# A change to a kernel

A Trainium2 kernel in raw Bass for eight cores. Each change is traced through the code before it is run; then its result is given, and at the end why.

## The inputs

From the reference program:

~~~python
kernel_name = 'mk_sandwich_d1_jaxref_1024_b5df21'
~~~

The reference program's inputs, by name, type and shape, before any split over the cores:

~~~text
L0_attn_x: float32 [4, 4096, 1024]
L0_attn_w_qkv: float32 [3072, 1024]
L0_attn_b_qkv: float32 [3072]
L0_attn_w_out: float32 [1024, 1024]
L0_attn_b_out: float32 [1024]
L0_attn_omega: float32 [2, 16, 64, 32]
L0_attn_quad_nodes: float32 [2]
L0_attn_quad_weights: float32 [2]
L0_ffn_rail_maker: float32 [4, 64, 16, 16]
L0_ffn_rail_up_proj: float32 [4, 64, 64, 16]
L0_ffn_w_cproj: float32 [1024, 16384]
~~~

## The kernel

This version passes the check below. Parts that the changes do not touch are left out, as marked.

~~~python
import numpy as np
from collections import Counter
from contextlib import ExitStack
import concourse.bass as bass
import concourse.mybir as mybir
from concourse.bass_utils import run_bass_kernel_spmd
F32 = mybir.dt.float32
BF16 = mybir.dt.bfloat16
AF = mybir.ActivationFunctionType
ALU = mybir.AluOpType
AP = bass.AP
B, T, DM = 4, 4096, 1024
NOWN = 2048
DB = 8
# ... lines 15 to 20 left out
NB, NC = 16, 8
NT = 16
NG = 16
STR = [(g, tb) for tb in range(4) for g in range(2)] + [(g, tb) for g in range(2, NG) for tb in range(4)]
# ... lines 25 to 38 stand in the diff
HEADS = ((0, 6), (6, 12), (12, 16))
def p_order(b):
    if b < 0:
        return []
    if b == 0:
        return ([("TX", 0, 0), ("TX", 0, 1)] + [("K", 0, i) for i in range(4)]
                + [("TX", 1, 0), ("TX", 1, 1)] + [("K", 1, i) for i in range(4)]
                + [("V", 0, 0), ("V", 0, 1), ("V", 1, 0), ("V", 1, 1), ("V", 0, 2), ("V", 0, 3)]
                + [("TX", 2, 0), ("V", 1, 2), ("TX", 2, 1), ("V", 1, 3)])
# ... lines 48 to 50 left out
    own, inner, z_in = NC <= b < NB, a >= NC, z >= NC
    if b < NC:
        return ([("K", b, i) for i in range(4)] + [("V", b, j) for j in range(3)]
                + [("TX", b + 1, 0), ("V", b, 3), ("TX", b + 1, 1)])
# ... lines 55 to 102 left out
    own, inner = NC <= b < NB, a >= NC
# ... lines 104 to 119 left out
    return o
P_USE = [u for b in range(-1, NB + 1) for u in p_order(b)]
# ... lines 122 to 127 stand in the diff
    return 4 * b + j + 1
def nk_count(b, h):
    return 2 * b + h + 1 if b < NC else NC + b + 1
def build_nc():
# ... lines 132 to 134 left out
    x_own = dram_in("x_own", (NOWN, DM))
    x_carry = dram_in("x_carry", (NOWN, DM))
    cscale = dram_in("cscale", (128, 1))
    wqkvT = dram_in("wqkvT", (DM, 3 * DM))
    bqkv_c = dram_in("bqkv_c", (128, 16))
    bvo_row = dram_in("bvo_row", (1, 2 * DM))
    woutT = dram_in("woutT", (DM, DM))
# ... lines 142 to 157 left out
    with es:
# ... lines 159 to 168 left out
        biasrows = sb("biasrows", (2, 2 * DM), BF16)
        ones2 = sb("ones2", (2, 128), BF16)
# ... lines 171 to 200 left out
        S = {s: es.enter_context(nc.semaphore("sem_" + s)) for s in SEMS}
        with nc.psum_tensor("psS", [128, 512], F32) as psS, \
             nc.psum_tensor("psX", [128, 1024], F32) as psX, \
             nc.psum_tensor("psF0", [128, 512], F32) as psF0, \
             nc.psum_tensor("psF1", [128, 512], F32) as psF1, \
             nc.psum_tensor("psP0", [128, 512], F32) as psP0, \
             nc.psum_tensor("psP1", [128, 512], F32) as psP1, \
             nc.psum_tensor("psP2", [128, 512], F32) as psP2:
            psF, psP = [psF0, psF1], [psP0, psP1, psP2]
        with nc.psum_tensor("ps_below", [128, 5 * 512], F32), \
             nc.psum_tensor("psPt0", [128, 1024], BF16) as psPt0, \
             nc.psum_tensor("psPt1", [128, 1024], BF16) as psPt1, \
             nc.psum_tensor("psPt2", [128, 1024], BF16) as psPt2:
            psPt = [psPt0, psPt1, psPt2]
# ... lines 215 to 217 left out
        def sba(n, shp, dt):
            return es_attn.enter_context(nc.sbuf_tensor(n, list(shp), dt))
        wk_bf = sba("wk_bf", (128, DB * 1024), BF16)
        wv_bf = sba("wv_bf", (128, DB * 1024), BF16)
        wq_bf = sba("wq_bf", (128, DB * 1024), BF16)
# ... lines 223 to 228 stand in the diff
        va = [sba("va0", (128, 2 * 1056), BF16), sba("va1", (128, 2 * 1056), BF16)]
        kT = [sba("kT0", (128, 2048), BF16), sba("kT1", (128, 2048), BF16)]
        pk = sba("pk", (128, 1024), F32)
        eK = sba("eK", (128, 1024), BF16)
        sK = sba("sK", (128, 1024), BF16)
        S_sb = sba("S_sb", (128, 8 * 132), BF16)
# ... lines 235 to 244 left out
        kf = sbo("kf", (128, 2048), BF16)
        ctx = [sbo("ctx0", (128, DM), BF16), sbo("ctx1", (128, DM), BF16)]
        ctxT = [sbo("ctxT0", (128, DM), BF16), sbo("ctxT1", (128, DM), BF16)]
# ... lines 248 to 264 left out
        def tensor_program(t):
            n = Counter()
            heldP, heldF = {}, {}
            def p_bank(use, freed, count):
                assert P_USE[n["P"]] == use
                n["P"] += 1
                k = P_BANK[use]
                if k in heldP:
                    t.wait_ge(S[heldP[k][0]], heldP[k][1])
                heldP[k] = (freed, count)
                return k
            def f_bank(use, freed, count):
# ... lines 277 to 281 left out
                heldF[k] = (freed, count)
                return psF[k]
            def turn(bank, src):
                for db in range(DB):
                    m = t.transpose(psPt[bank][:, db * 128:(db + 1) * 128],
# ... lines 287 to 302 stand in the diff
                bank = p_bank(("TL", 0, k), "a_tl", k + 1)
                t.wait_ge(S["v_lt"], k + 1)
                turn(bank, lnt[k % 2]).then_inc(S["p_tl"], 1)
            def proj(k, w, b, i, jj):
                for db in range(DB):
                    c = db * 1024 + (2 * i + jj) * 128
                    m = t.matmul(psP[k][:, jj * 256:(jj + 1) * 256], w[:, c:c + 128],
                                 AP(xT[b % 2], db * 128, [[2048, 128], [1024, 2], [1, 128]]),
                                 start=(db == 0), stop=(db == DB - 1))
                return m
            def proj_k(b, i, jj):
# ... lines 314 to 323 stand in the diff
                        t.wait_ge(S["dwk1"], 16)
                m = proj(P_BANK["K", b, i], wk_bf, b, i, jj)
                if jj:
                    m.then_inc(S["p_k"], 1)
            def proj_q(b, i, jj):
                if jj == 0:
                    p_bank(("Q", b, i), "a_zq", 4 * (b - NC) + i + 1)
                    if b == NC and i == 0:
                        t.wait_ge(S["dwq"], 16)
                m = proj(P_BANK["Q", b, i], wq_bf, b, i, jj)
                if jj:
                    m.then_inc(S["p_q"], 1)
# ... lines 336 to 355 stand in the diff
                for hf in halves:
                    for tt in range(2):
                        for q in range(4):
                            sc, c = (4 * hf + q) * 256 + tt * 128, 16 * hf + 8 * tt + 2 * q
                            m = t.matmul(ps[:, c:c + 2], sq[:, sc:sc + 128], sel2_bf[:, :],
                                         start=True, stop=True)
                m.then_inc(S["p_nk"], 1)
            def om_k(b, u):
                h, tt = u // 2, u % 2
                ps = f_bank(("MK", b, u), "v_znk", 4 * b + u + 1)
                t.wait_ge(S["a_zk"], 4 * b + 2 * h + 2)
                for q in range(4):
                    jb = 4 * h + q
                    m = t.matmul(ps[:, q * 128:(q + 1) * 128],
# ... lines 370 to 372 left out
            def norm_q(b):
                ps = f_bank(("NQ", b, 0), "v_nq", b - NC + 1)
                t.wait_ge(S["a_sqq"], 2 * (b - NC) + 2)
# ... lines 376 to 380 left out
                m.then_inc(S["p_nq"], 1)
# ... lines 382 to 387 left out
            def spread_q(a, i):
                ps = f_bank(("BQ", a, i), "v_znq", 4 * (a - NC) + i + 1)
                t.wait_ge(S["a_rnq"], a - NC + 1)
                spread(ps, rnQ, i).then_inc(S["p_bq"], 1)
            def om(ps, zn, i):
                for jj in range(2):
                    jb = 2 * i + jj
                    c = (i % 2) * 512 + jj * 256
                    m = t.matmul(ps[:, jj * 256:(jj + 1) * 256], omega_bf[:, jb * 128:(jb + 1) * 128],
                                 zn[:, c:c + 256], start=True, stop=True)
                return m
            def om_q(a, i):
                ps = f_bank(("MQ", a, i), "a_fq", 4 * (a - NC) + i + 1)
                t.wait_ge(S["v_znq"], 4 * (a - NC) + i + 1)
# ... lines 402 to 408 stand in the diff
                    for hh in range(2):
                        kw = {} if hh == 0 else {"tile_position": (0, 64)}
                        kc = c * 1024 + p * 128 + hh * 64
                        vc = c * 1056 + (2 * p + hh) * 66
                        m = t.matmul(psS[hh * 64:hh * 64 + 64, p * 64:p * 64 + 64],
                                     kT[a % 2][:, kc:kc + 64], va[a % 2][:, vc:vc + 64],
                                     start=(a == 0 and c == 0 and p == 0), stop=True,
                                     skip_group_check=True, **kw)
                m.then_inc(S["p_S"], 1)
            def key_sums(a, c, chunks):
                n["ks"] += 1
                ps = f_bank(("KS", a, c), "v_ks", n["ks"])
                t.wait_ge(S["v_fk"], 2 * a + 2)
                for p in range(8):
                    for cc in chunks:
                        kc = cc * 1024 + p * 128
                        m = t.matmul(ps[:, p:p + 1], kT[a % 2][:, kc:kc + 128], onec[:, :],
                                     start=(cc == chunks[0]), stop=(cc == chunks[-1]))
                m.then_inc(S["p_ks"], 1)
            def scores(a, c, h):
                k = 4 * (a - NC) + 2 * c + h
# ... lines 430 to 436 stand in the diff
                    for hh in range(2):
                        kw = {} if hh == 0 else {"tile_position": (64, 0)}
                        m = t.matmul(psX[:, hh * 512 + pp * 128:hh * 512 + pp * 128 + 128],
                                     kf[hh * 64:hh * 64 + 64, k0:k0 + 128],
                                     qf[hh * 64:hh * 64 + 64, s0:s0 + 128],
                                     start=True, stop=True, **kw)
                m.then_inc(S["p_x"], 1)
            def context(a, c, g):
                u = 6 * (a - NC) + 3 * c + g
                ps = psP[p_bank(("C", a, 3 * c + g), "v_ctx", u + 1)]
                t.wait_ge(S["v_A"], 4 * (a - NC) + 2 * c + (1 if g == 0 else 2))
                t.wait_ge(S["a_S"], 1 + 2 * (a - NC) + c)
                t.wait_ge(S["v_ks"], NC + 2 * (a - NC) + c)
                h0, h1 = HEADS[g]
                for p in range(h0 // 2, h1 // 2):
                    o = (2 * p - h0) * 65
                    t.matmul(ps[:, o:o + 130], qf[:, p * 256 + c * 128:p * 256 + c * 128 + 128],
                             AP(S_sb, p * 132, [[1056, 128], [66, 2], [1, 65]]), start=True, stop=False)
                    for e in range(2):
                        ca = (p // 4) * 1024 + e * 512 + (p % 4) * 128
                        vc = c * 1056 + (2 * p + e) * 66
                        m = t.matmul(ps[:, o + 65 * e:o + 65 * e + 65], Am[:, ca:ca + 128],
                                     va[a % 2][:, vc:vc + 65], start=False, stop=(e == 1))
                m.then_inc(S["p_c"], 1)
            def outp(a, j, part):
# ... lines 462 to 470 stand in the diff
                             wout_bf[:, db * 1024 + oh * 512:db * 1024 + oh * 512 + 512],
                             start=(db == 0), stop=False)
                if part:
                    t.matmul(ps[:, :], ones2[:, :], biasrows[:, 1024 + oh * 512:1536 + oh * 512],
                             start=False, stop=True).then_inc(S["p_o"], 1)
            def rails_build(r):
                if r:
                    t.wait_ge(S["v_rb"], r)
                else:
                    t.wait_ge(S["drt"], 32)
# ... lines 481 to 490 left out
            t.wait_ge(S["deye"], 16)
# ... lines 492 to 497 left out
            t.wait_ge(S["dcst"], 16 * 2)
# ... lines 499 to 570 left out
            t.wait_ge(S["dcs2"], 16 * 4)
            for b in range(NC, NB):
                a, z = b - 1, b - 2
                inner, z_in = a >= NC, z >= NC
# ... lines 575 to 725 left out
            def late_tl(k):
                t.wait_ge(S["a_ge"], n["ra"])
                t.wait_ge(S["v_lt"], k + 1)
                turn(0, lnt[k % 2]).then_inc(S["p_tl"], 1)
                n["tl"] = k + 1
            def c_proj(T):
# ... lines 732 to 737 left out
                for cc in range(8):
                    if tt == 0 and cc % 4 == 0:
                        t.wait_ge(S["a_ge"], 2 * st + cc // 4 + 1)
                    for oh in range(2):
                        c = (T % 2) * 1024 + oh * 512
                        m = t.matmul(psB[:, c:c + 512],
                                     hb[st % 3][:, cc * 512 + tt * 128:cc * 512 + tt * 128 + 128],
                                     wcb[grp % 2][:, cc * 1024 + oh * 512:cc * 1024 + oh * 512 + 512],
                                     start=(cc == 0), stop=(cc == 7))
                m.then_inc(S["p_cp"], 1)
# ... lines 748 to 754 stand in the diff
            n["tl"] = NA
            rails_batch(0)
# ... lines 757 to 763 left out
        def vector_program(v):
# ... lines 765 to 779 left out
            def tx(b, tt):
                v.wait_ge(S["p_tx"], 2 * b + tt + 1)
                if b >= 2:
# ... lines 783 to 799 stand in the diff
                v.tensor_scalar(nrmK[:, c], psF[F_BANK["NK", b, h]][:, c],
                                1e-24, NSCALE, op0=ALU.max, op1=ALU.mult).then_inc(S["v_nk"], 1)
            def norm_q(b):
                v.wait_ge(S["p_nq"], b - NC + 1)
                v.tensor_scalar(nrmQ[:, :], psF[F_BANK["NQ", b, 0]][:, 0:256], 1e-24, NSCALE,
                                op0=ALU.max, op1=ALU.mult).then_inc(S["v_nq"], 1)
# ... lines 806 to 816 left out
            def zn_q(a, i):
                u = 4 * (a - NC) + i
                v.wait_ge(S["p_bq"], u + 1)
                if u >= 2:
                    v.wait_ge(S["p_mq"], u - 1)
                v.tensor_tensor(znQ[:, (i % 2) * 512:(i % 2) * 512 + 512], zQ[:, i * 512:i * 512 + 512],
                                psF[F_BANK["BQ", a, i]][:, :], op=ALU.mult).then_inc(S["v_znq"], 1)
            def feat_k(b, h):
                v.wait_ge(S["a_fk"], 2 * b + h + 1)
                if h == 0 and b >= 2:
                    v.wait_ge(S["p_S"], 2 * (b - 1))
                    v.wait_ge(S["p_ks"], b - 1 if b - 2 < NC else NC + 2 * (b - 1 - NC))
                v.tensor_scalar(eK[:, :], eK[:, :], E20, EM20, op0=ALU.min, op1=ALU.max)
                v.drain()
                v.tensor_tensor(AP(kT[b % 2], h * 512, [[2048, 128], [1024, 2], [1, 512]]),
                                AP(sK, 0, [[1024, 128], [512, 2], [1, 512]]),
                                AP(eK, 0, [[1024, 128], [512, 2], [1, 512]]),
                                op=ALU.mult).then_inc(S["v_fk"], 1)
            def feat_q(a, i):
                v.wait_ge(S["a_fq"], 4 * (a - NC) + i + 1)
                if a > NC and i == 0:
                    v.wait_ge(S["p_c"], 6 * (a - NC))
                e = eQ[:, (i % 2) * 512:(i % 2) * 512 + 512]
                s = sQ[:, (i % 2) * 512:(i % 2) * 512 + 512]
                v.tensor_scalar(e, e, E20, EM20, op0=ALU.min, op1=ALU.max)
                v.drain()
                v.tensor_tensor(qf[:, i * 512:i * 512 + 512], s, e,
                                op=ALU.mult).then_inc(S["v_fq"], 1)
            def key_sums(a, c, k):
                v.wait_ge(S["p_ks"], k)
# ... lines 847 to 849 left out
                v.tensor_copy(AP(S_sb, 64 * 1056 + 130, [[1056, 64], [132, 8]]),
                              kc_run[64:128, :]).then_inc(S["v_ks"], 1)
            def mask(a, c, h):
                k = 4 * (a - NC) + 2 * c + h
                v.wait_ge(S["p_x"], k + 1)
                if k >= 2:
                    v.wait_ge(S["p_c"], 6 * (a - NC) + 3 * (c - 1) + (2 if h == 0 else 3))
                v.tensor_tensor(AP(Am, h * 1024, [[2048, 128], [128, 8], [1, 128]]),
                                AP(psX, 0, [[1024, 128], [128, 8], [1, 128]]),
                                AP(tri_bf, 0, [[128, 128], [0, 8], [1, 128]]),
                                op=ALU.mult).then_inc(S["v_A"], 1)
            def context(a, c, g):
# ... lines 862 to 864 left out
                ps = psP[P_BANK["C", a, 3 * c + g]]
                v.wait_ge(S["p_c"], u + 1)
                if a > NC and g == 0:
                    v.wait_ge(S["p_tc"], 2 * (a - 1 - NC) + c + 1)
# ... lines 869 to 872 left out
                v.tensor_tensor(AP(ctx[c], h0 * 64, [[DM, 128], [64, nh], [1, 64]]),
                                AP(ps, 0, [[512, 128], [65, nh], [1, 64]]),
                                AP(dnm, 6, [[12, 128], [1, nh], [0, 64]]),
                                op=ALU.mult).then_inc(S["v_ctx"], 1)
            def o_stats(a, j):
                hh, oh = 4 * (a - NC) + j, j % 2
                k = hh // 2
                v.wait_ge(S["a_o"], hh + 1)
                if oh == 0 and k:
                    v.drain()
                v.bn_stats(st2[:, 6 * oh:6 * oh + 6], ao[oh][:, :]).then_inc(S["v_sh"], 1)
                if oh:
                    v.drain()
                    v.bn_aggr(mv2[:, 2 * k:2 * k + 2], st2[:, 0:12]).then_inc(S["v_s2"], 1)
            def out_resid(k):
                r = k % 2
                v.wait_ge(S["a_r2"], k + 1)
                v.wait_ge(S["dai%d" % r], 16 * (k // 2 + 1))
                v.wait_ge(S["dxt%d" % r], 16 * (k // 2 + 1))
                v.scalar_tensor_tensor(xt[r][:, :], ai[r][:, :], rs2[:, NT + k:NT + k + 1], xt[r][:, :],
                                       op0=ALU.mult, op1=ALU.add).then_inc(S["v_x1"], 1)
                v.tensor_tensor(cm2[:, k:k + 1], mv2[:, 2 * k:2 * k + 1], rs2[:, NT + k:NT + k + 1],
                                op=ALU.mult)
            def out_stats(k):
                v.drain()
                stats(mv3[:, 2 * (k % 2):2 * (k % 2) + 2], xt[k % 2], k % 2).then_inc(S["v_s3"], 1)
            def out_norm(k):
                tt = k % 2
                v.wait_ge(S["a_r3"], k + 1)
                if k >= 2:
                    v.wait_ge(S["p_tl"], k - 1)
                v.tensor_scalar(lnt[tt][:, :], xt[k % 2][:, :], mv3[:, 2 * tt:2 * tt + 1],
                                rs3[:, 2 + tt:3 + tt], op0=ALU.subtract,
                                op1=ALU.mult).then_inc(S["v_lt"], 1)
# ... lines 907 to 926 left out
            v.wait_ge(S["din"], 16 * 3)
# ... lines 928 to 934 left out
            v.wait_ge(S["dbf"], 16)
            v.wait_ge(S["a_hi"], 1)
# ... lines 937 to 947 left out
            tx(1, 0)
            zn_k(0, 1)
            tx(1, 1)
            for vv in va:
# ... lines 952 to 954 left out
            feat_k(0, 0)
# ... lines 956 to 958 left out
            feat_k(0, 1)
            zn_k(1, 0)
            zn_k(1, 1)
            ln1_stats(2, 0)
            ln1_stats(2, 1)
# ... lines 964 to 975 stand in the diff
                ln1_stats(b + 1, 0)
                ln1_stats(b + 1, 1)
                norm_k(b, 0, (0,))
# ... lines 979 to 993 stand in the diff
                a, z = b - 1, b - 2
                inner, nxt, z_in = a >= NC, b + 1 < NB, z >= NC
# ... lines 996 to 1008 stand in the diff
                    feat_q(a, 0)
                    zn_q(a, 2)
                    feat_q(a, 1)
                    zn_q(a, 3)
                if z_in:
# ... lines 1014 to 1016 left out
                if inner:
                    feat_q(a, 2)
                if z_in:
# ... lines 1020 to 1035 stand in the diff
                    mask(a, 1, 0)
                    context(a, 0, 1)
# ... lines 1038 to 1045 left out
                    out_resid(k)
                if inner:
# ... lines 1048 to 1055 stand in the diff
                if inner:
                    context(a, 1, 0)
# ... lines 1058 to 1060 left out
                    key_sums(a, 1, ks + 2)
                norm_q(b)
# ... lines 1063 to 1073 stand in the diff
            feat_q(a, 1)
            zn_q(a, 3)
            mask(a, 0, 0)
            o_stats(z, 2)
            feat_q(a, 2)
            feat_q(a, 3)
# ... lines 1080 to 1083 left out
            mask(a, 1, 0)
            context(a, 0, 1)
# ... lines 1086 to 1096 stand in the diff
            for j in range(4):
                o_stats(a, j)
            out_norm(6)
            out_norm(7)
            def add_x1(tile, h0, h1):
# ... lines 1102 to 1105 left out
                v.tensor_tensor(oacc[:, c + h0:c + h1], oacc[:, c + h0:c + h1], x1t[r][:, h0:h1],
                                op=ALU.add).then_inc(S["v_fin"], 1)
# ... lines 1108 to 1113 left out
            for T in range(NSTR * 4):
# ... lines 1115 to 1137 left out
                else:
                    v.tensor_tensor(acc, acc, part, op=ALU.add).then_inc(S["v_oa"], 1)
# ... lines 1140 to 1154 left out
        def scalar_program(a_):
            a = a_
            def rstd(ready, count, var, tmp, out, done, eps=EPS):
                a.wait_ge(S[ready], count)
                a.activation(tmp, var, AF.Ln, bias=EPS)
                a.drain()
                a.activation(out, tmp, AF.Exp, scale=-0.5).then_inc(S[done], 1)
            def ln1_rstd(b):
                rstd("v_st1", 2 * b + 2, AP(mv1, 1, [[4, 128], [2, 2]]), rs1[:, 0:2], rs1[:, 2:4], "a_rs1")
            def evict(z, ps, i, col):
                for jj in range(2):
                    c = i * 512 + jj * 256
                    m = a.activation(z[:, c:c + 256], ps[:, jj * 256:jj * 256 + 256], AF.Identity,
                                     bias=bqkv_sb[:, col + 2 * i + jj:col + 1 + 2 * i + jj])
# ... lines 1169 to 1177 stand in the diff
                    a.wait_ge(S["p_mk"], 4 * (b - 1) + 2 * (i // 2) + 2)
                evict(zK, psP[P_BANK["K", b, i]], i, 8).then_inc(S["a_zk"], 1)
            def evict_q(b, i):
                a.wait_ge(S["p_q"], 4 * (b - NC) + i + 1)
                if b > NC:
                    a.wait_ge(S["v_znq"], 4 * (b - NC - 1) + i + 1)
                evict(zQ, psP[P_BANK["Q", b, i]], i, 0).then_inc(S["a_zq"], 1)
            def square_k(b, j):
                a.drain()
                if b > NC:
                    a.wait_ge(S["p_nq"], b - NC)
# ... lines 1189 to 1192 left out
            def square_q(b, j):
                a.drain()
                a.wait_ge(S["p_nk"], nk_count(b, 0))
                a.activation(sq[:, j * 1024:j * 1024 + 1024], zQ[:, j * 1024:j * 1024 + 1024],
                             AF.Square).then_inc(S["a_sqq"], 1)
# ... lines 1198 to 1204 left out
            def inv_q(b):
                a.wait_ge(S["v_nq"], b - NC + 1)
                a.activation(nrmQ[:, :], nrmQ[:, :], AF.Ln)
                a.drain()
                a.activation(rnQ[:, :], nrmQ[:, :], AF.Exp, scale=-0.5,
                             bias=cst_b[:, 2:3]).then_inc(S["a_rnq"], 1)
            def feat_k(b, h):
                a.wait_ge(S["v_znk"], 4 * b + 2 * h + 2)
                if b or h:
                    a.wait_ge(S["v_fk"], 2 * b + h)
                w = 9 if b < NC else 6
                for r in range(2):
                    e, q, x = (AP(y, 32 * r, [[1024, 128], [64, 16], [1, 32]]) for y in (eK, sK, pk))
                    a.activation(e, x, AF.Exp, bias=svecs[:, 4 + r:5 + r], scale=svecs[:, 1 + r:2 + r])
                    m = a.activation(q, x, AF.Square, scale=svecs[:, w + 1 + r:w + 2 + r])
                m.then_inc(S["a_fk"], 1)
            def feat_q(q, i):
                u = 4 * (q - NC) + i
                r = slice((i % 2) * 512, (i % 2) * 512 + 512)
                a.wait_ge(S["p_mq"], u + 1)
                if u >= 2:
                    a.wait_ge(S["v_fq"], u - 1)
                ps = psF[F_BANK["MQ", q, i]]
# ... lines 1228 to 1239 stand in the diff
                       AP(psS, 0, [[512, 64], [64, 8], [1, 64]]))
                a.copy(AP(S_sb, 64 * 1056 + 66, [[1056, 64], [132, 8], [1, 64]]),
                       AP(psS, 64 * 512, [[512, 64], [64, 8], [1, 64]])).then_inc(S["a_S"], 1)
            def evict_o(q, j):
                hh, oh = 4 * (q - NC) + j, j % 2
                a.wait_ge(S["p_o"], hh + 1)
                if hh >= 2:
                    a.wait_ge(S["v_sh"], hh - 1)
                    a.wait_ge(S["dao%d" % oh], 16 * (hh // 2))
                a.copy(ao[oh][:, :], psP[P_BANK["O", q, j]][:, :]).then_inc(S["a_o"], 1)
            def rstd2(k):
                rstd("v_s2", k + 1, mv2[:, 2 * k + 1:2 * k + 2], rs2[:, k:k + 1],
                     rs2[:, NT + k:NT + k + 1], "a_r2")
            def rstd3(k):
                tt = k % 2
                rstd("v_s3", k + 1, mv3[:, 2 * tt + 1:2 * tt + 2], rs3[:, tt:tt + 1],
                     rs3[:, 2 + tt:3 + tt], "a_r3")
            def rstd3_two(k):
                a.wait_ge(S["v_s3"], k + 2)
                a.activation(rs3[:, 0:2], AP(mv3, 1, [[4, 128], [2, 2]]), AF.Ln, bias=EPS)
                a.drain()
                a.activation(rs3[:, 2:4], rs3[:, 0:2], AF.Exp, scale=-0.5).then_inc(S["a_r3"], 2)
            def tl(k):
                a.wait_ge(S["p_tl"], k + 1)
                if k < 4:
                    if k:
                        a.wait_ge(S["dl3"], 16 * k)
                    a.copy(stg[:, :], psPt[P_BANK["TL", 0, k]][:, :]).then_inc(S["a_tl"], 1)
                else:
                    bank = P_BANK["TL", 0, k] if k < NA else 0
                    if k == 4:
                        a.wait_ge(S["p_v"], 4 * NB)
                    a.copy(l3[k // 4][:, (k % 4) * 1024:(k % 4) * 1024 + 1024],
                           psPt[bank][:, :]).then_inc(S["a_tl"], 1)
# ... lines 1274 to 1284 left out
            a.wait_ge(S["dbf"], 16)
            a.copy(biasrows[0:1, :], bvo_f[:, :]).then_inc(S["a_hi"], 1)
# ... lines 1287 to 1305 left out
            feat_k(0, 0)
# ... lines 1307 to 1309 left out
            feat_k(0, 1)
            evict_k(1, 3)
# ... lines 1312 to 1328 stand in the diff
                square_k(b, 0)
                ln1_rstd(b + 1)
                evict_k(b, 2)
# ... lines 1332 to 1350 stand in the diff
                evict_k(b, 2)
                if inner:
                    feat_q(q, 1)
                if z_in:
                    evict_o(z, 2)
                evict_k(b, 3)
                square_k(b, 1)
                if inner:
# ... lines 1359 to 1374 stand in the diff
                    tl(k - 1)
                feat_k(b, 1)
# ... lines 1377 to 1381 left out
                evict_q(b, 1)
                square_q(b, 0)
# ... lines 1384 to 1389 stand in the diff
                square_q(b, 1)
                if k >= 0:
# ... lines 1392 to 1395 left out
                    evict_o(q, 1)
                inv_q(b)
# ... lines 1398 to 1403 stand in the diff
            feat_q(q, 2)
            evict_o(z, 3)
            feat_q(q, 3)
# ... lines 1407 to 1414 stand in the diff
            evict_o(q, 3)
            rstd2(NT - 1)
            gelu(0)
            gelu(1)
            def last_rstd(tile):
# ... lines 1420 to 1424 left out
                a.activation(rsf[:, r:r + 1], smf[:, 8 + r:9 + r], AF.Ln, bias=EPS, scale=1.0 / DM)
# ... lines 1426 to 1450 left out
        def sync_program(s):
            for tt in range(2):
                s.dma_start(xl[tt][:, :], tok(x_carry, tt)).then_inc(S["dxl%d" % tt], 16)
            for sbuf, dr in ((qnw_sb, qnw_col), (bqkv_sb, bqkv_c), (cscale_sb, cscale)):
                s.dma_start(sbuf[:, :], dr[:, :]).then_inc(S["din"], 16)
# ... lines 1456 to 1460 left out
            def spill(a, j):
                hh, oh = 4 * (a - NC) + j, j % 2
                s.wait_ge(S["a_o"], hh + 1)
                s.dma_start(AP(ao_dr, (hh // 2) * 128 * DM + oh * 512, [[DM, 128], [1, 512]]),
                            ao[oh][:, :]).then_inc(S["dao%d" % oh], 16)
# ... lines 1466 to 1471 stand in the diff
                if b - 2 >= NC:
                    spill(b - 2, 2)
# ... lines 1474 to 1483 left out
            s.wait_ge(S["p_v"], 4 * NB)
# ... lines 1485 to 1488 left out
            s.wait_ge(S["v_lt"], NT)
# ... lines 1490 to 1506 left out
        def gpsimd_program(g):
# ... lines 1508 to 1510 left out
            g.dma_start(eye_bf[:, :], c_eye[:, :]).then_inc(S["deye"], 16)
# ... lines 1512 to 1515 left out
            for sbuf, dr in ((sel2_bf, c_sel2), (omega_bf, omega_bd)):
                g.dma_start(sbuf[:, :], dr[:, :]).then_inc(S["dcst"], 16)
# ... lines 1518 to 1521 left out
            for sbuf, dr in ((tri_bf, c_tri), (diagmask_bf, c_diagmask), (selN_bf, c_selN),
                             (selT_bf, c_selT)):
                g.dma_start(sbuf[:, :], dr[:, :]).then_inc(S["dcs2"], 16)
            g.wait_ge(S["dlo"], 16)
            g.dma_start(rmt_bf[:, :], rmt[:, :]).then_inc(S["drt"], 16)
            g.dma_start(rut_bf[:, :], rut[:, :]).then_inc(S["drt"], 16)
            dst, src = wpart(wq_bf, 0, 0, 8)
            g.dma_start(dst, src).then_inc(S["dwq"], 16)
            g.dma_start(AP(wout_bf, 0, [[DB * 1024, 128], [1024, 8], [1, 1024]]),
                        AP(woutT, 0, [[1024, 128], [128 * 1024, 8], [1, 1024]])
                        ).then_inc(S["dwo"], 16)
# ... lines 1533 to 1536 left out
            def tile_in(k):
                r = k % 2
                if k >= 2:
                    g.wait_ge(S["v_x1"], k - 1)
# ... lines 1541 to 1543 left out
                if k >= 2:
                    g.wait_ge(S["dx1%d" % r], 16 * (k // 2))
                    g.wait_ge(S["v_lt"], k - 1)
                g.dma_start(xt[r][:, :], tok(x_own, k)).then_inc(S["dxt%d" % r], 16)
            def tile_out(k):
                g.wait_ge(S["v_x1"], k + 1)
# ... lines 1550 to 1556 left out
            for k in range(NA):
                tile_out(k)
                if k == 5:
                    g.wait_ge(S["p_q"], 4 * NC)
# ... lines 1561 to 1588 left out
def stage_inputs(L0_attn_x, L0_attn_w_qkv, L0_attn_b_qkv, L0_attn_w_out,
# ... lines 1590 to 1596 left out
    bvo_row = np.ascontiguousarray(np.concatenate(
# ... lines 1598 to 1664 left out
~~~

## The check

Each version is built for the chip and then run in the instruction-level simulator with its race detector on. The run must end, and the outputs must be finite and agree with the reference within bounds. A version can fail by a data race, a semaphore race, a deadlock, NaN or inf, wrong values, a read of memory that it has not written, or a refusal by the build. The simulator fills memory that was never written with NaN and refuses most reads of bytes that still belong to an earlier tile. The race detector takes semaphore waits and drains, with what follows from them, as order. Queue order serves between TensorE's matmuls and transposes, except in the row-tile case below; on another engine it does not order a compute instruction's write after an earlier compute instruction's read, whatever the distance. It also counts as data races, when nothing orders them, two engines on one PSUM bank and 32-partition quadrant, reads included; two matmuls from different row tiles of one tiling mode into one bank and quadrant; and two Pool instructions in which different Q7 cores both read or both write the same 16 partitions, the cores being counted from each operand's start partition. A wait on an engine's compute instruction covers its earlier compute instructions. Most reads of SBUF or PSUM bytes last written under another tensor's name are refused, padding included.

## Change 1, to the kernel above

~~~diff
--- before.py
+++ after.py
@@ -25,14 +25,14 @@
 NSTR = len(STR)
 NA = 6
 SEMS = (
-    "din", "deye", "dcst", "dcs2", "dwk0", "dwk1", "dwv0", "dwv1", "dwq", "dwo", "drt", "dbf", "dlo",
+    "din", "deye", "dcst", "dcs2", "dwk0", "dwk1", "dwv0", "dwv1", "dwq", "dwo", "drt", "dbf", "dbv", "dlo",
     "dxl0", "dxl1", "dao0", "dao1", "dai0", "dai1", "dxt0", "dxt1", "dx10", "dx11", "dl3",
     "dwc0", "dwc1", "dlt", "dxr0", "dxr1", "dxr2", "dxr3", "dout",
     "v_sv", "a_sv", "v_ini", "a_hi", "v_lo", "v_cst", "v_st1", "a_rs1", "v_lnx", "p_tx", "v_tx", "a_tx",
     "p_k", "a_zk", "a_sqk", "p_nk", "v_nk", "a_rnk", "p_mk", "v_znk", "a_fk", "v_fk",
-    "p_tk", "v_tk", "p_q", "a_zq", "a_sqq", "p_nq", "v_nq", "a_rnq", "p_bq", "v_znq", "p_mq",
-    "a_fq", "v_fq", "p_v", "a_v", "p_S", "a_S", "p_ks", "v_ks", "p_x", "v_A", "p_c", "v_ctx",
-    "p_tc", "v_tc", "p_o", "a_o", "v_sh", "v_s2", "a_r2", "v_x1", "v_s3", "a_r3", "v_lt",
+    "p_tk", "a_tk", "p_q", "a_zq", "a_sqq", "p_nq", "v_nq", "a_rnq", "p_bq", "v_znq", "p_mq",
+    "a_fq", "v_fq", "p_v", "v_v", "p_S", "a_S", "p_ks", "v_ks", "p_x", "v_A", "p_c", "v_ctx",
+    "p_tc", "a_tc", "p_o", "a_o", "v_sh", "v_s2", "a_r2", "v_x1", "v_s3", "a_r3", "v_lt",
     "p_tl", "a_tl", "p_rb", "v_rb", "p_ra", "a_ge", "p_cp", "v_oa", "v_sm", "a_rf", "v_nmf",
     "a_ap", "v_fin",
 )
@@ -122,6 +122,12 @@
 F_USE = [u for b in range(NB + 1) for u in f_order(b)]
 P_BANK = {u: i % 3 for i, u in enumerate(P_USE)}
 F_BANK = {u: i % 2 for i, u in enumerate(F_USE)}
+def tx_done(b, tt):
+    if b < 2:
+        return "v_tx", 2 * b + tt + 1
+    if b <= NC:
+        return ("v_tx", b + 3) if tt == 0 else ("a_tx", b - 1)
+    return "a_tx", NC - 1 + 2 * (b - NC - 1) + tt + 1
 def v_count(b, j):
     if b < 2:
         return 4 * (j // 2) + 2 * b + j % 2 + 1
@@ -223,6 +229,7 @@
         wout_bf = sba("wout_bf", (128, DB * 1024), BF16)
         xl = [sba("xl0", (128, DM), F32), sba("xl1", (128, DM), F32)]
         lnx = [sba("lnx0", (128, DM), BF16), sba("lnx1", (128, DM), BF16)]
+        bvo = sba("bvo", (128, DM), F32)
         xT = [sba("xT0", (128, 2048), BF16), sba("xT1", (128, 2048), BF16)]
         zK = sba("zK", (128, 2048), BF16)
         sq = sba("sq", (128, 2048), BF16)
@@ -287,16 +294,15 @@
                                     src[:, db * 128:(db + 1) * 128], eye_bf[:, :])
                 return m
             def tx(b, tt):
-                freed = ("v_tx", 2 * b + tt + 1) if b <= NC else ("a_tx", 2 * (b - NC - 1) + tt + 1)
-                k = p_bank(("TX", b, tt), *freed)
+                k = p_bank(("TX", b, tt), *tx_done(b, tt))
                 t.wait_ge(S["v_lnx"], 2 * b + tt + 1)
                 turn(k, lnx[tt]).then_inc(S["p_tx"], 1)
             def tk(a, c):
-                k = p_bank(("TK", a, c), "v_tk", 2 * (a - NC) + c + 1)
+                k = p_bank(("TK", a, c), "a_tk", 2 * (a - NC) + c + 1)
                 t.wait_ge(S["v_fk"], 2 * a + 2)
                 turn(k, kT[a % 2][:, c * 1024:c * 1024 + 1024]).then_inc(S["p_tk"], 1)
             def tc(a, c):
-                k = p_bank(("TC", a, c), "v_tc", 2 * (a - NC) + c + 1)
+                k = p_bank(("TC", a, c), "a_tc", 2 * (a - NC) + c + 1)
                 t.wait_ge(S["v_ctx"], 6 * (a - NC) + 3 * c + 3)
                 turn(k, ctx[c]).then_inc(S["p_tc"], 1)
             def tl(k):
@@ -314,10 +320,9 @@
                 if jj == 0:
                     p_bank(("K", b, i), "a_zk", 4 * b + i + 1)
                     if i == 0:
-                        if b <= NC:
-                            t.wait_ge(S["v_tx"], 2 * b + 2)
-                        else:
-                            t.wait_ge(S["a_tx"], 2 * (b - NC))
+                        for tt in range(2):
+                            done, count = tx_done(b, tt)
+                            t.wait_ge(S[done], count)
                     if b == 0 and i == 0:
                         t.wait_ge(S["dwk0"], 16)
                     if b == 0 and i == 2:
@@ -336,20 +341,16 @@
             def proj_v(b, j, part):
                 oh, tt = j // 2, j % 2
                 if part == 0:
-                    p_bank(("V", b, j), "a_v", v_count(b, j))
+                    p_bank(("V", b, j), "v_v", v_count(b, j))
                     if b == 0 and tt == 0:
                         t.wait_ge(S["dwv%d" % oh], 16)
-                    if b == 0 and j == 0:
-                        t.wait_ge(S["a_hi"], 1)
-                        t.wait_ge(S["dlo"], 16)
                 ps = psP[P_BANK["V", b, j]]
                 for db in range(4 * part, 4 * part + 4):
-                    t.matmul(ps[:, :], xT[b % 2][:, tt * 1024 + db * 128:tt * 1024 + db * 128 + 128],
-                             wv_bf[:, db * 1024 + oh * 512:db * 1024 + oh * 512 + 512],
-                             start=(db == 0), stop=False)
+                    m = t.matmul(ps[:, :], xT[b % 2][:, tt * 1024 + db * 128:tt * 1024 + db * 128 + 128],
+                                 wv_bf[:, db * 1024 + oh * 512:db * 1024 + oh * 512 + 512],
+                                 start=(db == 0), stop=(db == 7))
                 if part:
-                    t.matmul(ps[:, :], ones2[:, :], biasrows[:, oh * 512:oh * 512 + 512],
-                             start=False, stop=True).then_inc(S["p_v"], 1)
+                    m.then_inc(S["p_v"], 1)
             def norm_k(b, h, halves):
                 ps = f_bank(("NK", b, h), "v_nk", nk_count(b, h))
                 t.wait_ge(S["a_sqk"], 2 * b + halves[-1] + 1)
@@ -402,7 +403,7 @@
                 om(ps, znQ, i).then_inc(S["p_mq"], 1)
             def state(a, c):
                 t.wait_ge(S["v_fk"], 2 * a + 2)
-                t.wait_ge(S["a_v"], v_count(a, 3))
+                t.wait_ge(S["v_v"], v_count(a, 3))
                 if a >= NC:
                     t.wait_ge(S["a_S"], 1 + 2 * (a - NC) + c)
                 for p in range(8):
@@ -430,7 +431,7 @@
                 if k:
                     t.wait_ge(S["v_A"], k)
                 t.wait_ge(S["v_fq"], 4 * (a - NC) + 2 * h + 2)
-                t.wait_ge(S["v_tk"], 2 * (a - NC) + c + 1)
+                t.wait_ge(S["a_tk"], 2 * (a - NC) + c + 1)
                 for pp in range(4):
                     s0 = (4 * h + pp) * 256 + c * 128
                     k0 = c * 1024 + (4 * h + pp) * 128
@@ -462,9 +463,11 @@
                 tt, oh = j // 2, j % 2
                 if part == 0:
                     p_bank(("O", a, j), "a_o", 4 * (a - NC) + j + 1)
-                    t.wait_ge(S["v_tc"], 2 * (a - NC) + tt + 1)
+                    t.wait_ge(S["a_tc"], 2 * (a - NC) + tt + 1)
                     if a == NC and j == 0:
                         t.wait_ge(S["dwo"], 16)
+                        t.wait_ge(S["a_hi"], 1)
+                        t.wait_ge(S["dlo"], 16)
                 ps = psP[P_BANK["O", a, j]]
                 for db in range(4 * part, 4 * part + 4):
                     t.matmul(ps[:, :], ctxT[tt][:, db * 128:db * 128 + 128],
@@ -748,7 +751,7 @@
             t.wait_ge(S["a_o"], 4 * NC)
             t.wait_ge(S["v_A"], 4 * NC)
             t.wait_ge(S["v_ctx"], 6 * NC)
-            t.wait_ge(S["v_tc"], 2 * NC)
+            t.wait_ge(S["a_tc"], 2 * NC)
             t.wait_ge(S["v_ks"], NC + 2 * NC - 1)
             t.wait_ge(S["a_fq"], 4 * NC)
             t.wait_ge(S["a_S"], 1 + 2 * NC - 1)
@@ -783,17 +786,15 @@
                     v.wait_ge(S["p_v"], v_count(b - 2, 3))
                 v.tensor_copy(xT[b % 2][:, tt * 1024:tt * 1024 + 1024],
                               psPt[P_BANK["TX", b, tt]][:, :]).then_inc(S["v_tx"], 1)
-            def tk(a, c):
-                v.wait_ge(S["p_tk"], 2 * (a - NC) + c + 1)
-                if a > NC:
-                    v.wait_ge(S["p_x"], 4 * (a - NC))
-                v.tensor_copy(kf[:, c * 1024:c * 1024 + 1024],
-                              psPt[P_BANK["TK", a, c]][:, :]).then_inc(S["v_tk"], 1)
-            def tc(a, c):
-                v.wait_ge(S["p_tc"], 2 * (a - NC) + c + 1)
-                if a > NC:
-                    v.wait_ge(S["p_o"], 4 * (a - 1 - NC) + 2 * c + 2)
-                v.tensor_copy(ctxT[c][:, :], psPt[P_BANK["TC", a, c]][:, :]).then_inc(S["v_tc"], 1)
+            def evict_v(b, j):
+                oh, tt = j // 2, j % 2
+                v.wait_ge(S["p_v"], v_count(b, j))
+                if b == 0 and j == 0:
+                    v.wait_ge(S["dbv"], 16)
+                v.tensor_tensor(AP(va[b % 2], tt * 1056 + oh * 528, [[2 * 1056, 128], [66, 8], [1, 64]]),
+                                AP(psP[P_BANK["V", b, j]], 0, [[512, 128], [64, 8], [1, 64]]),
+                                AP(bvo, oh * 512, [[DM, 128], [64, 8], [1, 64]]),
+                                op=ALU.add).then_inc(S["v_v"], 1)
             def norm_k(b, h, halves):
                 c = slice(16 * halves[0], 16 * halves[-1] + 16)
                 v.wait_ge(S["p_nk"], nk_count(b, h))
@@ -964,12 +965,19 @@
             norm_k(1, 1, (1,))
             ln1_apply(2, 0)
             ln1_apply(2, 1)
+            evict_v(0, 0)
+            evict_v(0, 1)
+            evict_v(1, 0)
             feat_k(1, 0)
             zn_k(1, 2)
+            evict_v(1, 1)
             zn_k(1, 3)
+            evict_v(0, 2)
+            evict_v(0, 3)
             tx(2, 0)
-            tx(2, 1)
+            evict_v(1, 2)
             feat_k(1, 1)
+            evict_v(1, 3)
             key_sums(0, 0, 1)
             for b in range(2, NC):
                 a = b - 1
@@ -979,15 +987,18 @@
                 zn_k(b, 0)
                 zn_k(b, 1)
                 ln1_apply(b + 1, 0)
+                evict_v(b, 0)
                 ln1_apply(b + 1, 1)
                 if 2 <= b < 6:
                     rails_build(b - 2)
+                evict_v(b, 1)
                 norm_k(b, 1, (1,))
+                feat_k(b, 0)
                 tx(b + 1, 0)
-                feat_k(b, 0)
+                evict_v(b, 2)
                 zn_k(b, 2)
                 zn_k(b, 3)
-                tx(b + 1, 1)
+                evict_v(b, 3)
                 key_sums(a, 0, b)
                 feat_k(b, 1)
             for b in range(NC, NB):
@@ -996,13 +1007,8 @@
                 ks = NC + 2 * (a - NC)
                 k = b - NC - 2
                 if inner:
-                    tk(a, 0)
                     zn_q(a, 0)
                     zn_q(a, 1)
-                if z_in:
-                    tc(z, 1)
-                if inner:
-                    tk(a, 1)
                 if k >= 1:
                     out_norm(k - 1)
                 if inner:
@@ -1020,16 +1026,21 @@
                     o_stats(z, 3)
                 norm_k(b, 0, (0, 1))
                 if inner:
+                    feat_q(a, 3)
+                evict_v(b, 0)
+                if inner:
                     mask(a, 0, 0)
-                    feat_q(a, 3)
                 zn_k(b, 0)
+                evict_v(b, 1)
                 zn_k(b, 1)
                 if inner:
                     mask(a, 0, 1)
+                evict_v(b, 2)
                 if nxt:
                     ln1_stats(b + 1, 1)
                 feat_k(b, 0)
                 zn_k(b, 2)
+                evict_v(b, 3)
                 zn_k(b, 3)
                 if inner:
                     context(a, 0, 0)
@@ -1048,8 +1059,6 @@
                     mask(a, 1, 1)
                 if nxt:
                     ln1_apply(b + 1, 1)
-                if inner:
-                    tc(a, 0)
                 feat_k(b, 1)
                 if k >= 0:
                     out_stats(k)
@@ -1063,11 +1072,8 @@
                 if inner:
                     o_stats(a, 1)
             a, z = NB - 1, NB - 2
-            tk(a, 0)
             zn_q(a, 0)
             zn_q(a, 1)
-            tc(z, 1)
-            tk(a, 1)
             out_norm(5)
             feat_q(a, 0)
             zn_q(a, 2)
@@ -1086,11 +1092,9 @@
             context(a, 0, 2)
             key_sums(a, 0, NC + 2 * (a - NC) + 1)
             mask(a, 1, 1)
-            tc(a, 0)
             context(a, 1, 0)
             context(a, 1, 1)
             context(a, 1, 2)
-            tc(a, 1)
             out_stats(6)
             out_resid(7)
             out_stats(7)
@@ -1169,9 +1173,23 @@
                 return m
             def tx(b, tt):
                 a.wait_ge(S["p_tx"], 2 * b + tt + 1)
-                a.wait_ge(S["p_q" if b - 2 >= NC else "p_v"], 4 * (b - 2 - NC) + 4 if b - 2 >= NC else 4 * (b - 2) + 4)
+                if b - 2 >= NC:
+                    a.wait_ge(S["p_q"], 4 * (b - 2 - NC) + 4)
+                else:
+                    a.wait_ge(S["p_v"], v_count(b - 2, 3))
                 a.copy(xT[b % 2][:, tt * 1024:tt * 1024 + 1024],
                        psPt[P_BANK["TX", b, tt]][:, :]).then_inc(S["a_tx"], 1)
+            def tk(q, c):
+                a.wait_ge(S["p_tk"], 2 * (q - NC) + c + 1)
+                if q > NC:
+                    a.wait_ge(S["p_x"], 4 * (q - NC))
+                a.copy(kf[:, c * 1024:c * 1024 + 1024],
+                       psPt[P_BANK["TK", q, c]][:, :]).then_inc(S["a_tk"], 1)
+            def tc(q, c):
+                a.wait_ge(S["p_tc"], 2 * (q - NC) + c + 1)
+                if q > NC:
+                    a.wait_ge(S["p_o"], 4 * (q - 1 - NC) + 2 * c + 2)
+                a.copy(ctxT[c][:, :], psPt[P_BANK["TC", q, c]][:, :]).then_inc(S["a_tc"], 1)
             def evict_k(b, i):
                 a.wait_ge(S["p_k"], 4 * b + i + 1)
                 if b:
@@ -1228,12 +1246,6 @@
                 a.activation(eQ[:, r], ps[:, :], AF.Exp, bias=svecs[:, 3:4], scale=svecs[:, 0:1])
                 a.activation(sQ[:, r], ps[:, :], AF.Square,
                              scale=svecs[:, 6:7]).then_inc(S["a_fq"], 1)
-            def evict_v(b, j):
-                oh, tt = j // 2, j % 2
-                a.wait_ge(S["p_v"], v_count(b, j))
-                a.copy(AP(va[b % 2], tt * 1056 + oh * 528, [[2 * 1056, 128], [66, 8], [1, 64]]),
-                       AP(psP[P_BANK["V", b, j]], 0, [[512, 128], [64, 8], [1, 64]])
-                       ).then_inc(S["a_v"], 1)
             def state(count):
                 a.wait_ge(S["p_S"], count)
                 a.copy(AP(S_sb, 0, [[1056, 64], [132, 8], [1, 64]]),
@@ -1312,17 +1324,9 @@
             square_k(1, 1)
             inv_k(1, 0, (0,))
             ln1_rstd(2)
-            evict_v(0, 0)
-            evict_v(0, 1)
             feat_k(1, 0)
             inv_k(1, 1, (1,))
-            evict_v(1, 0)
-            evict_v(1, 1)
-            evict_v(0, 2)
-            evict_v(0, 3)
             feat_k(1, 1)
-            evict_v(1, 2)
-            evict_v(1, 3)
             for b in range(2, NC):
                 evict_k(b, 0)
                 evict_k(b, 1)
@@ -1332,19 +1336,22 @@
                 evict_k(b, 3)
                 inv_k(b, 0, (0,))
                 square_k(b, 1)
-                evict_v(b, 0)
-                evict_v(b, 1)
                 feat_k(b, 0)
                 inv_k(b, 1, (1,))
-                evict_v(b, 2)
-                evict_v(b, 3)
+                tx(b + 1, 1)
                 feat_k(b, 1)
             for b in range(NC, NB):
                 q, z = b - 1, b - 2
                 inner, nxt, z_in = q >= NC, b + 1 < NB, z >= NC
                 k = b - NC - 2
                 evict_k(b, 0)
+                if inner:
+                    tk(q, 0)
                 evict_k(b, 1)
+                if z_in:
+                    tc(z, 1)
+                if inner:
+                    tk(q, 1)
                 square_k(b, 0)
                 if inner:
                     feat_q(q, 0)
@@ -1359,16 +1366,12 @@
                     feat_q(q, 2)
                 if z_in:
                     evict_o(z, 3)
-                evict_v(b, 0)
                 if inner:
                     feat_q(q, 3)
                 inv_k(b, 0, (0, 1))
                 if z_in:
                     rstd2(2 * (z - NC) + 1)
-                evict_v(b, 1)
                 feat_k(b, 0)
-                evict_v(b, 2)
-                evict_v(b, 3)
                 if nxt:
                     ln1_rstd(b + 1)
                 if 0 <= k - 1 < NA:
@@ -1384,6 +1387,8 @@
                 if nxt:
                     tx(b + 1, 0)
                 evict_q(b, 2)
+                if inner:
+                    tc(q, 0)
                 if nxt:
                     tx(b + 1, 1)
                 evict_q(b, 3)
@@ -1398,6 +1403,9 @@
                 if inner:
                     rstd2(2 * (q - NC))
             q, z = NB - 1, NB - 2
+            tk(q, 0)
+            tc(z, 1)
+            tk(q, 1)
             feat_q(q, 0)
             feat_q(q, 1)
             evict_o(z, 2)
@@ -1407,8 +1415,10 @@
             rstd2(2 * (z - NC) + 1)
             tl(NA - 1)
             state(2 * q + 1)
+            tc(q, 0)
             evict_o(q, 0)
             evict_o(q, 1)
+            tc(q, 1)
             rstd2(2 * (q - NC))
             rstd3_two(6)
             evict_o(q, 2)
@@ -1466,6 +1476,7 @@
             s.dma_start(bvo_f[:, :], bvo_row[:, :]).then_inc(S["dbf"], 16)
             x_load(1, 0)
             x_load(1, 1)
+            s.dma_start(bvo[:, :], AP(bvo_row, 0, [[0, 128], [1, DM]])).then_inc(S["dbv"], 16)
             s.wait_ge(S["v_lo"], 1)
             s.dma_start(biasrows[1:2, :], bvo_lo[:, :]).then_inc(S["dlo"], 16)
             for b in range(NB):
~~~

### Trace

1. Hunks in order.
- SEMS: adds "dbv"; v_tk, v_tc and a_v become a_tk, a_tc and v_v.
- `tx_done`: new table giving which semaphore and count frees TX(b, tt).
- SBUF: `bvo` (128, 1024) F32, 4 KiB per partition.
- Tensor `tx`, `tk`, `tc`: hold tuples renamed. `proj_k`: waits on `tx_done` of both halves.
- `proj_v`: the bias matmul goes, with the waits on a_hi and dlo; stop falls on db == 7.
- `state`, `scores`, `outp` and the later tensor wait: renamed; `outp` gains the a_hi and dlo waits.
- Vector: `tk` and `tc` removed, `evict_v` added as an add of psP and `bvo` into `va`. Its calls go into the prologue, the b < NC loop and the b >= NC loop; `tx(2, 1)` and `tx(b + 1, 1)` leave.
- Scalar: `tx` wait reworded, `tk` and `tc` added, `evict_v` removed; `tx(b + 1, 1)`, `tk` and `tc` calls added.
- Sync: DMA of `bvo_row` into `bvo`, on dbv.

2. New operands. `bvo` is filled by `AP(bvo_row, 0, [[0, 128], [1, DM]])`, which repeats a DRAM source over 128 partitions; the Trainium skill allows a source to repeat. The first reader waits `v.wait_ge(S["dbv"], 16)` at (b, j) = (0, 0), a full DMA count, and later `evict_v` calls follow it on Vector. `evict_v` has one PSUM input and one SBUF input, output in SBUF, each an [8, 64] pattern over 512 columns. That is legal for VectorE. For oh = 1 the output starts at tt*1056 + 528 and its last element is 528 + 7*66 + 63 = 1053 < 1056. Closed.

3. Bias waits. On TensorE `biasrows` is now read first by `outp`, at a == NC and j == 0, part 0, after `t.wait_ge(S["a_hi"], 1)` and `t.wait_ge(S["dlo"], 16)`. The reading matmul is in part 1, later on the same queue. The V rows no longer touch `biasrows`. Closed.

4. v_v counts. `v_count` gives (0,0)=1, (0,1)=2, (1,0)=3, (1,1)=4, (0,2)=5, (0,3)=6, (1,2)=7, (1,3)=8. The Vector prologue calls `evict_v` in the order (0,0), (0,1), (1,0), (1,1), (0,2), (0,3), (1,2), (1,3). For b >= 2 the calls run j = 0..3 and the count is 4b + j + 1. These agree. `va` was initialised on Vector before `feat_k(0, 0)`, which contains `v.drain()`, so the add that follows is ordered after that write.

5. `tx_done` against the calls. The table gives:
- b = 0, 1: v_tx 1 to 4.
- b = 2: (2,0) is v_tx 5; (2,1) is a_tx 1.
- b = 3: (3,0) is v_tx 6; (3,1) is a_tx 2.
- b = 8: v_tx 11; a_tx 7.
- b = 9: a_tx 8 and 9.
So ScalarE must copy TX(2,1) first, then TX(3,1) up to TX(8,1), seven copies in all, before tx(9, 0).

6. Who calls tx(2, 1)? On Vector the hunk reads `tx(2, 0)`, then `-            tx(2, 1)`, then `+            evict_v(1, 2)`; that copy is gone. On Scalar the prologue hunk (old 1312 to 1328, new 1324 to 1332) ends `feat_k(1, 0)`, `inv_k(1, 1, (1,))`, `feat_k(1, 1)`, then `for b in range(2, NC):`. No `tx` stands there. The loop's new line is `tx(b + 1, 1)`, whose first trip, b = 2, is tx(3, 1).

7. Could an undisplayed line hold it? Left-out lines are untouched by the change. In the earlier version TX(2,1) was Vector's, and the old tensor table used a_tx only for b > NC, with its first increment for TX(9,0). A hidden Scalar tx(2, 1) would have shifted those counts. The hunk offsets also match: +12 after the 1228 hunk and +12 at 1312, so nothing is inserted between. The number of Scalar `tx` calls with b <= 8 is six (3 to 8), where the table needs seven.

8. The consequence, followed through. TensorE issues TX(2,1) near the end of `p_order(0)`, as `("TX", 2, 1), ("V", 1, 3)`, and p_tx reaches 6. When it comes to K(2, 0), `proj_k` with i == 0 runs over tt: v_tx >= 5 is met by Vector's tx(2, 0), then `t.wait_ge(S[done], count)` is a_tx >= 1. A bank reuse after TX(2,1) would ask for the same value through `heldP`.

9. What can raise a_tx to 1? Only Scalar's `tx`, first called as tx(3, 1) in trip b = 2. Ahead of it on the same queue stands `evict_k(2, 0)`, which needs K(2, 0), that is p_k = 9; `evict_k` takes its input from `P_BANK["K", b, i]`, which that projection has yet to write. Beyond that, tx(3, 1) itself begins `a.wait_ge(S["p_tx"], 2 * b + tt + 1)` = 8, and TX(3,0) and TX(3,1) come in `p_order(2)` after K(2, 0) to K(2, 3). So TensorE waits for ScalarE and ScalarE waits for TensorE. Vector stops as well: its block 2 work follows the K(2) projections.

10. Does anything stop the run earlier? In the prologue, `p_order(0)` gives positions V(0,0)=12 ... V(0,3)=17, TX(2,0)=18, V(1,2)=19, TX(2,1)=20, V(1,3)=21. V(1,2) at 19 reuses the bank of V(0,2) at 16, freed by v_v >= 5. Vector reaches `evict_v(0, 2)` after `zn_k(1, 3)`, whose inputs come from block 1 and do not need V(1,2). V(1,3) at 21 reuses the bank of TX(2,0) at 18, freed by v_tx 5. Vector's `tx(2, 0)` waits p_tx 5 and, for b - 2 = 0, p_v >= 6; both precede. `feat_k(1, 0)` on Scalar waits v_znk 6, supplied by zn_k(1, 1) earlier on Vector. The prologue therefore passes up to K(2, 0).

11. Remaining places, briefly. Scalar `tk` reads psPt after p_tk and writes `kf` after p_x of the preceding block; `scores` waits a_tk. `tc` writes `ctxT` after p_o, and `outp` waits a_tc. Vector's `context` overwrites `ctx` after p_tc, unchanged. No race shows among these, and they lie past the stop in any case.

12. Weighing. The fault is a missing evacuation of TX(2,1): removed from Vector, counted by `tx_done` as ScalarE's, and called by neither. It does not depend on the schedule, because a_tx stays 0 while TensorE waits for 1. The second half of xT[0] for block 2 would also never be written, but the wait stops every reader before that. The forecast is a deadlock at the first K projection of block 2.

Verdict before the run: it deadlocks (chance of passing: 3 in 100).

### Result

The version deadlocked.

~~~text
DeadlockException: Deadlock detected!
simulate(): machine quiescent with 5 timeline(s) still parked — deadlock:
  Core 0: PE waits for ACT, ACT waits for PE.
  Core 0: PE is stuck at I-463 (EventSemaphore, just before kernel.py:315): sem_a_tx (Sem144) is 0 and must be >= 1. ACT I-14398 (TensorCopy, kernel.py:1180) would add 1, but comes 42 instructions after I-14356, where ACT is stuck; 19 more instructions would add to it.
  Core 0: ACT is stuck at I-14356 (EventSemaphore, just before kernel.py:1171): sem_p_k (Sem145) is 8 and must be >= 9. PE I-479 (Matmult, kernel.py:315) would add 1, but comes 16 instructions after I-463, where PE is stuck; 55 more instructions would add to it.
  Core 0: SP is stuck at I-16421 (EventSemaphore, just before kernel.py:1470): sem_v_lnx (Sem141) is 6 and must be >= 7. DVE I-11882 (TensorScalarPtr, kernel.py:780) would add 1, but comes 10 instructions after I-11872, where DVE is stuck; 25 more instructions would add to it.
  Core 0: PL is stuck at I-16611 (EventSemaphore, just before kernel.py:1554): sem_v_rb (Sem192) is 0 and must be >= 4. DVE I-11889 (TensorTensor, kernel.py:910) would add 1, but comes 17 instructions after I-11872, where DVE is stuck; 3 more instructions would add to it.
  Core 0: DVE is stuck at I-11872 (EventSemaphore, just before kernel.py:801): sem_p_nk (Sem148) is 4 and must be >= 5. PE I-532 (Matmult, kernel.py:361) would add 1, but comes 69 instructions after I-463, where PE is stuck; 19 more instructions would add to it.
~~~

## Trying a fix

Steps 6 to 9 found it: PE, before K(2, 0), needs `sem_a_tx` at 1 and reads 0, while ACT waits in `evict_k(2, 0)` for `sem_p_k` 9 and reads 8. A repair must supply ScalarE's missing `tx(2, 1)` ahead of that wait.

~~~diff
--- before.py
+++ after.py
@@ -1328,4 +1328,5 @@
             inv_k(1, 1, (1,))
             feat_k(1, 1)
+            tx(2, 1)
             for b in range(2, NC):
                 evict_k(b, 0)
~~~

ACT already passed `feat_k(1, 1)` in the failed run, and the new copy waits only for p_tx 6 and p_v 6, which PE issues before K(2, 0). Seven ScalarE copies up to TX(8,1) now match `tx_done`. The p_v wait also protects xT[0]. The remaining risk is a second deadlock or race in the later blocks, where the moved `tk`, `tc` and `evict_v` have not yet run; their printed counts agree, so passing is likely. Chance of passing: 90 in 100.

The patched version passed the check.

The run confirms that the one missing ScalarE copy was what stopped the version, and that no deadlock or race showed in the later blocks; the patched version was not run on a chip. The patch cures the fault and gives up no part of the change. The copy queues behind `feat_k(1, 1)`; a place just before it, as the loop has it, also fits the printed waits but was not tried.

## Why change 1 failed

A wait must have an increment that is not queued behind the wait's own dependents. The rule comes from the code and the message. Before the change Vector's `tx(2, 1)`, queued right behind `tx(2, 0)`, raised v_tx to the 6 that `proj_k` asked for, and nothing on that path depended on K(2, 0).

A chip would hang too, since these are ordinary semaphore waits; the Trainium skill's page on debugging hangs lists unsatisfiable waits as a cause.

The trace in hindsight. The forecast was right, by the real cause. Steps 5, 6, 8 and 9 decided it, and they hold.

Step 7 rested partly on left-out lines, excluding a hidden call by the old counts; the result settles that. The result also supports step 10, since the run reached the wait before K(2, 0). Step 11's later accesses were not reached in that run; the patched version, with one line more, closes them in the simulator only.

To carry over. When a change hands buffer copies from one engine to another and renumbers the semaphore, list every call the new count table expects, the prologue's included, and match each with a call on the new engine that is not queued behind anything that needs a waiter on that count to have passed.
